# A change to a kernel

A Trainium2 kernel in raw Bass. Each change is traced through the code before it is run; then its result is given, and at the end why.

## The inputs

From the reference program:

~~~python
kernel_name = 'mk_seq_postln_d1_jaxref_r8_4b2c8f'
~~~

The reference program's inputs, by name, type and shape:

~~~text
L0_attn_hidden: float32 [4, 1024, 128]
L0_attn_norm1_w: float32 [128]
L0_attn_norm2_w: float32 [128]
L0_attn_g_wq: float32 [128, 128]
L0_attn_g_kv_down: float32 [128, 32]
L0_attn_g_k_up: float32 [32, 32]
L0_attn_g_v_up: float32 [32, 32]
L0_attn_g_wo: float32 [128, 128]
L0_attn_l_wq: float32 [128, 128]
L0_attn_l_wk: float32 [128, 32]
L0_attn_l_wv: float32 [128, 32]
L0_attn_l_wo: float32 [128, 128]
L0_ffn_sg_w: float32 [256, 128]
L0_ffn_su_w: float32 [256, 128]
L0_ffn_sd_w: float32 [128, 256]
L0_ffn_router_w: float32 [8, 128]
L0_ffn_routing_bias: float32 [8]
L0_ffn_wg: float32 [8, 256, 128]
L0_ffn_wu: float32 [8, 256, 128]
L0_ffn_wd: float32 [8, 128, 256]
~~~

## The kernel

This version passes the check below. Parts that the changes do not touch are left out, as marked.

~~~python
import math
from contextlib import ExitStack
import concourse.bass as bass
from concourse import mybir
F32 = mybir.dt.float32
U32 = mybir.dt.uint32
F16 = mybir.dt.float16
ALU = mybir.AluOpType
ACT = mybir.ActivationFunctionType
AX = mybir.AxisListType
P = 128
D = 128
HEADS = 16
GROUPS = 4
HD = 8
REP = HEADS // GROUPS
# ... lines 17 to 19 left out
TILES = B * TPB
WINDOW = 32
CT = 4
CN = CT * P
CHUNKS = TILES // CT
# ... lines 25 to 27 left out
VW = 32
EXPERTS = 8
# ... lines 30 to 36 left out
LN_EPS = 1e-05
BANK = 512
def nth(steps, name):
    return steps.index(name) + 1
LAYERS = 2
SLOT_COLS = 2 * BANK
RING_SLOTS = 2
PROB_SLOTS = 6
# ... lines 45 to 57 left out
LAST_LOCALS = 4
OUTSIDE = -61440.0
OUTSIDE_GAIN = 2.0 ** 15
POST = 3
LAST_POST = 2
# ... lines 63 to 67 left out
SHARE_TILES = tuple(CT * n for n in SHARE_CHUNKS)
TILES_SO_FAR = tuple(sum(SHARE_TILES[:n + 1]) for n in range(SHARES))
SHARE_FIRST = (0,) + TILES_SO_FAR[:-1]
POSITIONS = 2 * TILES + EXPERTS
SHARE_ENDS = tuple(2 * tiles - EXPERTS for tiles in TILES_SO_FAR[:-1]) + (POSITIONS,)
SHARE_BEGINS = (0,) + SHARE_ENDS[:-1]
SHARE_POSITIONS = tuple(end - begin for begin, end in zip(SHARE_BEGINS, SHARE_ENDS))
# ... lines 75 to 78 left out
LISTS = tuple(EXPERTS * (part + 1) for part in range(SHARES))
# ... lines 80 to 83 left out
ENDS = 16
# ... lines 85 to 107 left out
FIRST_STEP = -29
# ... lines 109 to 142 left out
FILL_PAIRS = [c * CT // 2 + pair for c in FILLED for pair in range(CT // 2)]
# ... lines 144 to 152 left out
class Steps:
    def __init__(self, engine, steps, semaphore, value):
        self.engine, self.steps, self.semaphore, self.value = engine, steps, semaphore, value
    def __call__(self, name, instruction, *operands):
        before = self.value(nth(self.steps, name) - 1)
        if not isinstance(before, int) or before:
            self.engine.wait_ge(self.semaphore, before)
        instruction(*operands).then_inc(self.semaphore, 1)
# ... lines 161 to 175 left out
def choose(dve, st, v, part, p_dve, ranked, stage):
    step = Steps(dve, P_DVE[part], p_dve, lambda n: n)
    tiles, positions, begin, entries = SHARE_TILES[part], SHARE_POSITIONS[part], SHARE_BEGINS[part], LISTS[part]
# ... lines 179 to 182 left out
    prob, is_, place, pick1, others, pick2, picks, slot = (
        v[n][:, 0:tiles, :] for n in ("prob", "is_", "place", "pick1", "others", "pick2", "picks", "slot"))
    top1, first, top2, total, slot1, slot2 = (
# ... lines 186 to 188 left out
    index, marked, table, base = st["index"], st["marked"], st["table"], v["base"]
# ... lines 190 to 207 left out
        step("first1", dve.tensor_reduce, first, place, AX.X, ALU.max)
# ... lines 209 to 224 left out
        for n, shift in enumerate(SHIFTS[part]):
# ... lines 226 to 254 left out
    if stage == "left":
        last_list = part * EXPERTS
        if part:
            if part == FINAL:
                second = ends[0][:, ENDS + EXPERTS:ENDS + 2 * EXPERTS]
# ... lines 260 to 271 left out
        for n, shift in enumerate(END_SHIFTS[part]):
# ... lines 273 to 286 left out
        step("place", dve.scalar_tensor_tensor, block, block, start[:, 0:1], st["numbers"][:, 0:positions], ALU.add, ALU.add)
        step("row", dve.tensor_scalar, st["row_table"][:, of_stage], block, float(P), None, ALU.mult)
        step("owners", dve.tensor_tensor, owners, per_entry(block, EXPERTS), per_position(st["regions"], EXPERTS), ALU.is_ge)
    if stage == "experts":
# ... lines 291 to 293 left out
        if part < FINAL:
# ... lines 295 to 297 left out
            step("newly", dve.tensor_tensor, newly, clipped[:, 1:entries + 1], clipped[:, 0:entries], ALU.subtract)
# ... lines 299 to 302 left out
    if stage == "weights":
        step("total", dve.tensor_tensor, total, top1, top2, ALU.add)
        step("inverse", dve.reciprocal, total, total)
        step("weight2", dve.tensor_tensor, marked[:, of_part, WEIGHT], top2, total, ALU.mult)
        step("gain", dve.tensor_tensor, top1, top1, top2, ALU.subtract)
        step("weight1", dve.tensor_tensor, marked[:, of_part, GAIN_AT], top1, total, ALU.mult)
def slot_order():
    order, step, local = [], FIRST_STEP, iter((1, b, qt) for b in range(B) for qt in range(TPB))
    banks = {}
    def add_local(bank):
        nonlocal step
        tile = next(local)
        step += PAUSES.get(tile, 0)
        order.append((tile, None, None, step))
        banks[tile] = bank
    for j, (b, qt) in enumerate((b, qt) for b in range(B) for qt in range(TPB)):
        start, inside = step, list(LOCAL_INSIDE.get((b, qt), []))
        banks[0, b, qt] = j % 2
        step += PAUSES.get((0, b, qt), 0)
        for kt in [qt] + list(range(qt)):
# ... lines 323 to 326 left out
            for pair in range(2):
                order.append(((0, b, qt), kt, pair, step))
# ... lines 329 to 335 left out
def attention_layers(nc, st):
# ... lines 337 to 340 left out
    chunk_of = {(layer, b, c + t): (layer, b, c) for layer, b, c in CHUNK_ORDER for t in range(SMALL.get((layer, b, c), CT))}
    halves_before = [sum(-(-SMALL.get(chunk, CT) // 2) for chunk in CHUNK_ORDER[:k]) for k in range(len(CHUNK_ORDER) + 1)]
# ... lines 343 to 345 left out
    for n, (tile, kt, pair, step) in enumerate(order):
        if kt is None:
            weighed_in.append((step + BAND_LAG, 0, n, tile, kt))
        elif pair:
# ... lines 350 to 357 left out
    tiles.sort(key=last_step.get)
    QTILES = len(tiles)
# ... lines 360 to 364 left out
    slots = [(position[tile], kt, pair) for tile, kt, pair, _ in order]
# ... lines 366 to 385 left out
    for q in range(QTILES):
        begin = max(last_weighed[q] + (LAST_POST if q >= QTILES - LAST_LOCALS else POST), added_step[-1] + 1 if q else FIRST_STEP)
        project_at[begin] = q
        added_step.append(begin)
    before = {}
    for q in sorted(range(QTILES), key=first_weighed.get):
        before[q] = next((p for p in sorted(range(QTILES), key=first_weighed.get, reverse=True)
# ... lines 393 to 397 left out
    def size_of(chunk):
        return SMALL.get(chunk, CT)
# ... lines 400 to 402 left out
        return PREPARE_SMALL if chunk in SMALL else PREPARE_FIRST if chunk == (0, 0, CT) else PREPARE_LOCAL if chunk[0] else PREPARE
    def stages_beside(starts, route_starts=()):
# ... lines 405 to 408 left out
        for chunk, start in zip(CHUNK_ORDER, starts):
            for when, *stage in table_of(chunk):
                if stage[0] in ("send_values", "spread_keys") and not chunk[0]:
                    continue
                beside.setdefault(start + when, []).append((chunk, *stage))
        return beside
    def banks_of(starts, route_starts=()):
# ... lines 416 to 419 left out
        for s in sorted(beside):
            for chunk, *stage in beside[s]:
                if stage[0] not in SIDE_MOVES:
                    continue
                bank = free_from.index(min(free_from))
# ... lines 425 to 433 left out
    for layer, b, c in CHUNK_ORDER[len(starts):]:
# ... lines 435 to 437 left out
        start = max(starts[-1] + SPACING + START_DELAYS.get((layer, b, c), 0), ready)
# ... lines 439 to 441 left out
    for chunk, start in zip(CHUNK_ORDER, starts):
# ... lines 443 to 452 left out
    for first, entries in ((starts[-1], FILL), (slot_step[N - LAST_LOCALS], FILL_END)):
        for when, *stage in entries:
            fills.setdefault(first + when, []).append(stage)
    STEPS_ALL = range(math.floor(min(beside)), math.ceil(max(max(beside), max(fills), added_step[-1])) + 1)
    ROPE = ["cosine", "sine_even", "sine_odd", "values"]
    NORM = ["head_sum", "head_mean", "head_square", "head_product", "head_factor", "head_scale", "normed"]
    SUM, SPLITS, PAIRINGS = 6, PARTS, 3
    with ExitStack() as ctx:
        def sb(name, shape, dt=F32):
            return ctx.enter_context(nc.sbuf_tensor(name, shape, dt))
        def ps(name, shape, dt=F32):
            return ctx.enter_context(nc.psum_tensor(name, shape, dt))
        def sem(name):
            return st["sem"](name)
# ... lines 467 to 470 left out
        sums = sb("sums", [P, REP, P // VW, VW])
        on = sb("on", [P, P // VW, REP, HD])
# ... lines 473 to 479 left out
        def scores_at(n, at_col, width):
            first = n % RING_SLOTS * SLOT_COLS + at_col
            return ps_s[:, first:first + width]
        def probs_at(n, at_col, width):
            first = n % PROB_SLOTS * SLOT_COLS + at_col
            return prob[:, first:first + width]
# ... lines 486 to 497 left out
        mean, rstd, spare = (sb(n, [P, CT]) for n in ("mean", "rstd", "spare"))
# ... lines 499 to 505 left out
        choice, half, weights = st["choice"], st["half"], st["weights"]
# ... lines 507 to 509 left out
        fill_gates, fill_silus, fill_ups, fill_hiddens, fill_downs, fill_moves, fill_adds = (
            sem(n) for n in ("fill_gates", "fill_silus", "fill_ups", "fill_hiddens", "fill_downs", "fill_moves", "fill_adds"))
        by_head = pairs[:].rearrange("p t s g i d -> p (t s g) i d")
        scored, exped, shut, banded, weighed = (sem(n) for n in ("scored", "exped", "shut", "banded", "weighed"))
        sums_turned, inverses, heads_ready, heads_turned, y_ready, added = (
            sem(n) for n in ("sums_turned", "inverses", "heads_ready", "heads_turned", "y_ready", "added"))
        squared, summed, logged, inverted = (sem(n) for n in ("squared", "summed", "logged", "inverted"))
        xn_ready, xt_turned, xt_ready, projected, rope, roped_ready = (
            sem(n) for n in ("xn_ready", "xt_turned", "xt_ready", "projected", "rope", "roped_ready"))
        head_squared, head_logged, head_inverted, norm, split, paired, turned, parts_out = (
            sem(n) for n in ("head_squared", "head_logged", "head_inverted", "norm", "split", "paired",
                             "turned", "parts_out"))
        values_out, keys_out = (sem(n) for n in ("values_out", "keys_out"))
        rows_cleared = sem("rows_cleared")
        r_loaded, r_dve, r_powered, r_turned, r_moved, r_logits, route_made = (
            sem(n) for n in ("r_loaded", "r_dve", "r_powered", "r_turned", "r_moved", "r_logits",
                             "route_made"))
        p_dve, p_exped, p_ranked = (st[n] for n in ("p_dve", "p_exped", "p_ranked"))
        R_STEPS = (["sum"] + [f"stats{t}" for t in range(CT)] + [f"moments{t}" for t in range(CT)]
                   + ["var_eps"] + [f"token{t}" for t in range(CT)] + ["logit"])
        TOKEN = f"token{CT - 1}"
        values_zeroed, blocks_zeroed, values_cleared, band_made, cleared = (
            sem(n) for n in ("values_zeroed", "blocks_zeroed", "values_cleared", "band_made", "cleared"))
# ... lines 533 to 535 left out
        def rope_value(k, h, name):
            return (halves_before[k] + h) * len(ROPE) + nth(ROPE, name)
        def norm_value(k, name):
            return k * len(NORM) + nth(NORM, name)
# ... lines 540 to 543 left out
        def turn_value(k, j):
            return turns_before(k) + (TURNS - 1, 0, 1).index(j) + 1
        def route_value(k, name):
            return k * len(R_STEPS) + nth(R_STEPS, name)
# ... lines 548 to 556 left out
        def fill_tokens(n):
            first = FILL_PAIRS[n] * 2 % CT
            return routed_tokens(FILL_PAIRS[n] * 2 // CT)[:, first:first + 2, :]
# ... lines 560 to 582 left out
        def at_every_step(attend, stages):
            for s in STEPS_ALL:
                for part, place in zip(attend, PLACES):
                    part(s)
                    for chunk, name, *where in beside.get(s + place, []):
                        if name in stages:
                            stages[name](chunk, chunk_number[chunk], *where)
                for name, n in fills.get(s, []):
# ... lines 591 to 643 left out
        def _(pool):
# ... lines 645 to 647 left out
            def square(chunk, k):
# ... lines 649 to 656 left out
                pool.tensor_tensor(sq[:, 0:size_of(chunk), :], x[:, tiles_of(chunk), :], x[:, tiles_of(chunk), :], ALU.mult
                                   ).then_inc(squared, 1)
                issued(squared, k + 1)
            def scale(chunk, k):
# ... lines 661 to 663 left out
                pool.tensor_tensor(xn[:, 0:n, :], x[:, tiles_of(chunk), :], rstd[:, 0:n].unsqueeze(2).to_broadcast([P, n, D]),
                                   ALU.mult).then_inc(xn_ready, 1)
                issued(xn_ready, k + 1)
            def add(chunk, k):
                cols = slice(0, size_of(chunk) * QK)
                pool.wait_ge(rope, rope_value(k, last_half(chunk), "sine_odd"))
                after(pool, norm, norm_value(k - 1, "normed"))
                pool.tensor_tensor(roped[:, cols], roped[:, cols], tsin[:, cols], ALU.add).then_inc(roped_ready, 1)
                issued(roped_ready, k + 1)
            def square_heads(chunk, k):
# ... lines 674 to 676 left out
                pool.tensor_tensor(sqh[:, cols], roped[:, cols], roped[:, cols], ALU.mult).then_inc(head_squared, 1)
# ... lines 678 to 718 left out
            def repeat_band():
# ... lines 720 to 728 left out
                pool.tensor_scalar(st["outside"], half_band[:], -OUTSIDE, OUTSIDE, ALU.mult, ALU.add).then_inc(band_made, 1)
                pool.tensor_scalar(st["outside_gain"], ident_half[:], OUTSIDE_GAIN, None, ALU.mult).then_inc(band_made, 1)
# ... lines 731 to 743 left out
            def make_route():
                pool.memset(half[:], -0.5).then_inc(route_made, 1)
# ... lines 746 to 758 left out
            def route_power(chunk, k):
                pool.wait_ge(r_dve, route_value(k, "var_eps"))
                pool.tensor_tensor(r_rstd[:], r_rstd[:], half[:, 0:CT], ALU.pow).then_inc(r_powered, 1)
                issued(r_powered, k + 1)
            def send(chunk, k, i):
# ... lines 764 to 770 left out
                pool.indirect_dma_start(
                    st["x_rows"], bass.IndirectOffsetOnAxis(ap=st["index"][:, t, n:n + 1], axis=0), st["marked"][:, t, :], None
                ).then_inc(st["dispatched"][part], 16)
                sent[part] = 16 * (i + 1)
            def fill_hidden(n):
# ... lines 776 to 780 left out
                pool.tensor_tensor(fill_hidden_to[n % FILL_BUFFERS], fill_up_to[n % FILL_BUFFERS], fill_gated_to[n % FILL_BUFFERS],
                                   ALU.mult).then_inc(fill_hiddens, 1)
# ... lines 783 to 808 left out
        def _(act):
            def invert(chunk, k):
# ... lines 811 to 813 left out
                act.activation(rstd[:, of], mean[:, of], ACT.Ln).then_inc(logged, 1)
                act.wait_ge(logged, k + 1)
                act.activation(rstd[:, of], rstd[:, of], ACT.Exp, scale=-0.5).then_inc(inverted, 1)
# ... lines 817 to 867 left out
        def _(dve):
            def refine(value, of, spare, semaphore, done, gain=1.0):
                steps = [(dve.tensor_tensor, spare, value, value, ALU.mult),
                         (dve.tensor_tensor, spare, spare, of, ALU.mult),
                         (dve.tensor_scalar, spare, spare, -0.5 * gain, 1.5 * gain, ALU.mult, ALU.add),
                         (dve.tensor_tensor, value, value, spare, ALU.mult)]
# ... lines 874 to 877 left out
            def sum_squares(chunk, k):
# ... lines 879 to 882 left out
                dve.tensor_scalar(mean[:, of], mean[:, of], 1.0 / D, RMS_EPS, ALU.mult, ALU.add).then_inc(summed, 1)
                if not k:
                    st["fold"]()
            def refine_tokens(chunk, k):
                dve.wait_ge(inverted, k + 1)
                of = slice(0, size_of(chunk))
                refine(rstd[:, of], mean[:, of], spare[:, of], summed, SUM * k + 2)
            def move_tokens(chunk, k):
# ... lines 891 to 897 left out
                dve.tensor_scalar(xt[:, cols], side_tokens(chunk)[:, cols], st["norm_w"][chunk[0]][:], None, ALU.mult
                                  ).then_inc(xt_ready, 1)
            def rotate(chunk, k, h):
# ... lines 901 to 904 left out
                after(dve, norm, norm_value(k - 1, "normed"))
                n = min(2, size_of(chunk) - 2 * h)
                pq = side_projected(chunk, h)[:, 0:n, 0:QK]
                half = pq.rearrange("p t (h i two) -> p t h i two", i=HD // 2, two=2)
# ... lines 909 to 912 left out
                dve.tensor_tensor(roped[:, cols].rearrange("p (t h d) -> p t h d", t=n, d=HD),
                                  pq.rearrange("p t (h d) -> p t h d", d=HD), cs, ALU.mult).then_inc(rope, 1)
                out = tsin[:, cols].rearrange("p (t h i two) -> p t h i two", t=n, i=HD // 2, two=2)
                sn = sin[:, tile:tile + n, :].rearrange("p t (i two) -> p t i two", two=2)
                for to in range(2):
                    dve.tensor_tensor(out[:, :, :, :, to], half[:, :, :, :, 1 - to],
                                      sn[:, :, :, to].unsqueeze(2).to_broadcast([P, n, QK // HD, HD // 2]),
                                      ALU.mult).then_inc(rope, 1)
# ... lines 921 to 931 left out
            def sum_heads(chunk, k):
# ... lines 933 to 936 left out
                dve.tensor_scalar(hs[:, of], hs[:, of], 1.0 / HD, RMS_EPS, ALU.mult, ALU.add).then_inc(norm, 1)
            def normalise(chunk, k):
# ... lines 939 to 943 left out
                dve.tensor_tensor(heads(sqh[:, cols]), heads(roped[:, cols]),
                                  hi[:, 0:n].unsqueeze(2).to_broadcast([P, n, HD]),
                                  ALU.mult).then_inc(norm, 1)
            def split_heads(chunk, k):
                dve.wait_ge(norm, norm_value(k, "normed"))
# ... lines 949 to 952 left out
                dve.tensor_tensor(by_head[:, of, 1, :], heads(sqh[:, cols]), by_head[:, of, 0, :], ALU.subtract
                                  ).then_inc(split, 1)
            def move_parts(chunk, k, j):
# ... lines 956 to 965 left out
                first, width = (c + 2 * j) * P, min(2, size_of(chunk) - 2 * j) * P
                dve.tensor_copy(qs[b % QUERY_BATCHES][:, :, first:first + width], side_parts(chunk, j)[:, :, 0:width]).then_inc(parts_out, 1)
            def turn_sums(q):
                dve.wait_ge(weighed, tile_weighed[q])
                after(dve, heads_ready, globals_before[q])
                dve.transpose(sums[:].rearrange("p r b v -> p (r b v)"), sums_bank(q).rearrange("p r q -> p (r q)")
                              ).then_inc(sums_turned, 1)
            def heads_of(q):
                dve.wait_ge(sums_turned, q + 1)
                inverse = sums_bank(q)[:, 0, 0:REP * P // VW].rearrange("p (r b) -> p r b", r=REP)
                dve.reciprocal(inverse, sums[:, :, :, HD]).then_inc(inverses, 1)
                dve.wait_ge(inverses, globals_before[q] + 1)
                after(dve, heads_turned, q)
                dve.tensor_tensor(on[:].rearrange("p b r d -> p r b d"), sums[:, :, :, 0:HD],
                                  inverse.unsqueeze(3).to_broadcast([P, REP, P // VW, HD]),
                                  ALU.mult).then_inc(heads_ready, 1)
# ... lines 982 to 984 left out
            def local_heads(q):
# ... lines 986 to 991 left out
                dve.tensor_tensor(ot[q % 2][:], values, local_inverse[q % 2][:], ALU.mult).then_inc(heads_turned, 1)
# ... lines 993 to 997 left out
            def band_of(n):
# ... lines 999 to 1001 left out
                dve.tensor_tensor(probs_at(n, 0, SLOT_COLS), probs_at(n, 0, SLOT_COLS), band[:], ALU.mult
# ... lines 1003 to 1019 left out
            def route_step(k):
                return Steps(dve, R_STEPS, r_dve, lambda n, k=k: k * len(R_STEPS) + n)
# ... lines 1022 to 1027 left out
            def route_stats(chunk, k):
                for t in range(CT):
                    route_step(k)(f"stats{t}", dve.bn_stats, r_stats[:, t, :], x[:, tiles_of(chunk).start + t, :])
            def route_moments(chunk, k):
                for t in range(CT):
                    route_step(k)(f"moments{t}", dve.bn_aggr, r_moments[:, t, :], r_stats[:, t, :])
                route_step(k)("var_eps", dve.tensor_scalar, r_rstd[:], r_moments[:, :, 1], LN_EPS, None, ALU.add)
            def route_token(chunk, k):
                dve.wait_ge(r_powered, k + 1)
                for t in range(CT):
                    of = x[:, tiles_of(chunk).start + t, :]
                    route_step(k)(f"token{t}", dve.tensor_scalar, of, of, r_moments[:, t, 0:1], r_rstd[:, t:t + 1],
                                  ALU.subtract, ALU.mult)
            def route_bias(chunk, k):
# ... lines 1042 to 1045 left out
                first = k * CT - SHARE_FIRST[part]
                route_step(k)("logit", dve.tensor_tensor, choice["logits"][part][:, first:first + CT, :], side_logits(chunk),
# ... lines 1048 to 1063 left out
        def _(pe, experts):
            side_free = [None] * SIDES
            open_tiles, weighed_locals = [], []
            def warm(*place):
                products, bank = WARM.get(place, (0, None))
# ... lines 1069 to 1137 left out
            def score(n):
                warm("score", n)
                q, kt, pair = slots[n]
                layer, b, qt = tiles[q]
                chunk = chunk_of[tiles[q]]
                if qt == chunk[2] and (kt == qt and pair == 0 or kt is None):
# ... lines 1144 to 1149 left out
                if layer:
# ... lines 1151 to 1160 left out
                    for m, (kb, at_query, width, at_col) in enumerate(blocks):
                        first = qt * P + at_query
                        last = pe.matmul(scores_at(n, at_col, REP * width).rearrange("p (r q) -> p r q", r=REP),
                                         kd[b % 2][:, kb, :], qs[b % QUERY_BATCHES][:, :, first:first + width],
# ... lines 1165 to 1167 left out
                for j in range(2):
                    g = 2 * pair + j
# ... lines 1170 to 1257 left out
            def attend_sums(s):
                for w in weigh_at.get(s, []):
# ... lines 1260 to 1264 left out
        st.update(added=added, exped=exped, fill_adds=fill_adds, attended=QTILES, scored=N)
        return streams
PAIRS = POSITIONS // 2
SHARE_PAIRS = tuple(end // 2 for end in SHARE_ENDS)
# ... lines 1269 to 1272 left out
SEQUENCE = [step for m in range(PAIRS + 1) for step in [("shared", j) for j, after in SHARED_AFTER.items() if after == m]
            + [("routed", m)] * (m < PAIRS)]
ROUTED_AT = {m: n for n, (kind, m) in enumerate(SEQUENCE) if kind == "routed"}
SHARED_AT = {j: n for n, (kind, j) in enumerate(SEQUENCE) if kind == "shared"}
EARLY_MARKS = {0: -1, 4: 5, 8: 7}
MARKED_AT = {EARLY_MARKS.get(m, ROUTED_AT[m] + 1): m // GROUP for m in range(0, PAIRS, GROUP)}
LATE_WORK = {0: ['sum', 'stats0'], 1: ['stats1', 'stats2', 'stats3', 'stats4'], 2: ['stats5', 'stats6', 'stats7', 'moments0', 'moments1', 'moments2'], 3: ['moments3', 'moments4', 'moments5', 'moments6', 'moments7', 'var_eps']}
# ... lines 1280 to 1284 left out
FINAL_SENDS = 13
POWER_AT = 0
PICK_AT = {1: {'blocks': 6, 'left': 6, 'ends': 7, 'starts': 7, 'past': 8, 'leaps': 8, 'rows': 8, 'experts': 9}, 2: {'prob': 10, 'first': 11, 'second': 12, 'third': 12, 'weights': 13, 'totals': 14, 'scan': 14, 'slots': 14, 'slot1': 14, 'slot2': 14, 'blocks': 15, 'left': 16, 'ends': 17, 'starts': 20, 'past': 20, 'leaps': 21, 'rows': 21, 'experts': 23}}
TURN_AT = {c: SHARED_AT[c * CT // 2] - 3 for c in range(LATE) if c not in FILLED} | {
    c: LATE_TURNS[c - LATE] for c in range(LATE, CHUNKS)}
# ... lines 1290 to 1307 stand in the diff
    with ExitStack() as ctx:
        def sb(name, shape, dt=F32):
            return ctx.enter_context(nc.sbuf_tensor(name, shape, dt))
        def ps(name, shape, dt=F32):
            return ctx.enter_context(nc.psum_tensor(name, shape, dt))
        def sem(name):
            return st["sem"](name)
# ... lines 1315 to 1325 left out
        acc = sb("acc", [P, TILES, D])
        chosen_y = [sb(f"chosen_y{f}", [P, CT, 2, D]) for f in range(CHUNKS)]
        result = [sb(f"result{p}", [P, CT, D]) for p in range(RESULTS)]
        stats = [sb(f"stats{f}", [P, CT, 6]) for f in range(CHUNKS)]
        moments = [sb(f"moments{f}", [P, CT, 2]) for f in range(CHUNKS)]
        rstd, shift = ([sb(f"{n}{f}", [P, CT]) for f in range(CHUNKS)] for n in ("rstd", "shift"))
# ... lines 1332 to 1338 left out
        x_loaded, l_dve, l_powered, l_tokens, l_logits = (
            sem(n) for n in ("x_loaded", "l_dve", "l_powered", "l_tokens", "l_logits"))
        p_dve, p_exped, p_ranked = (st[n] for n in ("p_dve", "p_exped", "p_ranked"))
        marks_read = sem("marks_read")
        y_sent = [sem(f"y_sent{part}") for part in range(SHARES)]
        rows_turned, rows_moved, tokens_turned, tokens_moved = (
            sem(n) for n in ("rows_turned", "rows_moved", "tokens_turned", "tokens_moved"))
        gates, silus, hiddens, downs, y_out, weights_copied = (
# ... lines 1347 to 1352 stand in the diff
        def after(engine, semaphore, value):
            if value > 0:
                engine.wait_ge(semaphore, value)
        def part_of(m):
            return sum(m >= end for end in SHARE_PAIRS)
        def sent_of(m):
# ... lines 1359 to 1364 stand in the diff
            return ps_gu[n % 2][:, 0]
        def up(n):
            return ps_gu[n % 2][:, 1]
        def turned_at(step):
            return [c for c, when in TURN_AT.items() if when == step]
        TURNED = sorted(TURN_AT, key=TURN_AT.get)
        streams = {}
        @of_engine(streams, "sync")
        def _(sp):
            sp.dma_start(x_in[:], st["hidden_tiles"][:, late, :]).then_inc(x_loaded, 16)
            def load_chosen(part):
# ... lines 1376 to 1382 stand in the diff
                    after(sp, p_dve[part_of(m)], picked(part_of(m), "row"))
                    sp.load(row_at, st["row_table"][0:1, 2 * m:2 * (m + GROUP)])
                    first_rows = [sp.snap(r, min_val=0, max_val=(X_BLOCKS - 1) * P) for r in row_at]
                if m in SHARE_PAIRS:
                    sp.wait_ge(dispatched[part_of(m)], 16 * 2 * SHARE_TILES[part_of(m)])
                after(sp, rows_turned, m - RING + 1)
                after(sp, marks_read, len(MARKS) * ((m - RING) // GROUP + 1))
                for t in range(2):
                    sp.dma_start(rows[:, m % RING, t, :], x_rows[bass.ds(first_rows[2 * (m % GROUP) + t], P), :]
# ... lines 1392 to 1399 stand in the diff
                pool.wait_ge(l_dve, nth(LATE_STEPS, "var_eps"))
                pool.tensor_tensor(l_rstd[:], l_rstd[:], st["half"][:], ALU.pow).then_inc(l_powered, 1)
            def dispatch():
                pool.wait_ge(p_dve[FINAL], picked(FINAL, "index2"))
                pool.wait_ge(l_tokens, LATE_TILES)
                for t in range(SHARE_FIRST[FINAL], TILES):
                    for k in range(2):
                        pool.indirect_dma_start(
                            x_rows, bass.IndirectOffsetOnAxis(ap=index[:, t, k:k + 1], axis=0), st["marked"][:, t, :], None
                        ).then_inc(dispatched[FINAL], 16)
            def send_y(m):
                pool.wait_ge(y_out, ROUTED_AT[m] + 1)
                for t in range(2):
                    pool.indirect_dma_start(
# ... lines 1414 to 1421 stand in the diff
                    pool.indirect_dma_start(
                        x_rows, bass.IndirectOffsetOnAxis(ap=index[:, t, k:k + 1], axis=0), st["marked"][:, t, :], None
                    ).then_inc(dispatched[1], 16)
            dispatch_rest()
            for m in range(PAIRS):
                if m == POWER_AT:
                    late_power()
                if m == FINAL_SENDS:
                    dispatch()
                for f in [f for f in results if POWER_BEFORE.get(f) == m]:
                    power(f)
# ... lines 1433 to 1438 stand in the diff
            copied_at = [[act.alloc_register(f"copied{s}_{k}") for k in range(2 * GROUP)] for s in range(2)]
            weights_at = {}
            def silu(n):
                act.wait_ge(gates, n + 1)
# ... lines 1443 to 1449 left out
            def move_tokens(c):
                act.wait_ge(tokens_turned, TURNED.index(c) + 1)
                act.activation(tokens_t[:, chunk(c), :], ps_x[:], ACT.Copy).then_inc(tokens_moved, 1)
            def copy_weights(m):
# ... lines 1454 to 1460 left out
                if m >= 2:
                    act.wait_ge(gates, ROUTED_AT[m - 2] + 1)
                for t, e in enumerate(weights_at[m]):
                    act.activation(expert_weights[m % 2][:, t, :], weights[:, bass.ds(e, 2 * FF)], ACT.Copy
# ... lines 1465 to 1476 stand in the diff
                                   scale=rstd[f][:, t:t + 1]).then_inc(f_result, 1)
            def late_tokens(begin, end):
                act.wait_ge(l_dve, nth(LATE_STEPS, "shift"))
                for t in range(begin, end):
# ... lines 1481 to 1485 left out
            for step in STEPS:
# ... lines 1487 to 1492 left out
                    late_tokens(*LATE_TOKENS[step])
                for c in turned_at(step):
                    move_tokens(c)
                if step == LATE_EXP_AT:
# ... lines 1497 to 1503 stand in the diff
            def late_step():
                return Steps(dve, LATE_STEPS, l_dve, lambda n: n)
            def late_step_of(name):
                step = late_step()
# ... lines 1508 to 1510 left out
                elif name == "var_eps":
                    step(name, dve.tensor_scalar, l_rstd[:], l_moments[:, :, 1], LN_EPS, None, ALU.add)
                else:
                    t = int(name[-1])
                    if name.startswith("stats"):
                        step(name, dve.bn_stats, l_stats[:, t, :], x[:, LATE * CT + t, :])
# ... lines 1517 to 1525 stand in the diff
                    step(f"moments{t}", dve.bn_aggr, moments[f][:, t, :], stats[f][:, t, :])
            def multiply(n):
                dve.wait_ge(silus, n + 1)
                after(dve, downs, n - 1)
                to = hidden_t[n % 2][:].rearrange("p f t n -> p (f t n)")
                dve.tensor_tensor(to, up(n), gated[n % 2][:], ALU.mult).then_inc(hiddens, 1)
            def move_y(n):
                dve.wait_ge(downs, n + 1)
                kind, m = SEQUENCE[n]
                if kind == "routed":
                    dve.wait_ge(marks_read, len(MARKS) * (m // GROUP + 1))
                    dve.tensor_tensor(y[m][:], ps_y[n % 2][:], of_weight[:, m, :].unsqueeze(2).to_broadcast([P, 2, D]), ALU.mult
                                      ).then_inc(y_out, 1)
                    return
                pair = slice(2 * m, 2 * m + 2)
                dve.tensor_tensor(acc[:, pair, :], x[:, pair, :], ps_y[n % 2][:], ALU.add).then_inc(y_out, 1)
            def read_marks(g):
                pairs = slice(g * GROUP, (g + 1) * GROUP)
                step = Steps(dve, MARKS, marks_read, lambda n: g * len(MARKS) + n)
# ... lines 1545 to 1549 left out
                of = rows[:, g * GROUP % RING:g * GROUP % RING + GROUP, :, :]
                step("is_first", dve.tensor_tensor, is_first[:], of[:, :, :, FIRST_EXPERT],
                     choice["expert"][:, 2 * g * GROUP:2 * (g + 1) * GROUP].rearrange("p (m t) -> p m t", t=2), ALU.is_equal)
                step("to_row", dve.scalar_tensor_tensor, to_row[:, pairs, :], is_first[:], -1.0, of[:, :, :, TO_ROW], ALU.mult,
# ... lines 1554 to 1564 stand in the diff
            for n in (-1, *STEPS):
                if 0 <= n < len(SEQUENCE):
                    multiply(n)
                if n in MARKED_AT:
                    read_marks(MARKED_AT[n])
                if 0 <= n - LAST < len(SEQUENCE):
# ... lines 1571 to 1576 stand in the diff
                    late_step_of(name)
                if n == LATE_SHIFT:
                    dve.wait_ge(l_powered, 1)
                    late_step()("shift", dve.scalar_tensor_tensor, l_shift[:], l_moments[:, :, 0], -1.0, l_rstd[:], ALU.mult, ALU.mult)
                if n == LOGITS_AT:
# ... lines 1582 to 1588 left out
                        dve.wait_ge(p_ranked[part], 1)
                    choose(dve, st, choice, part, p_dve[part], [ps_r[:, 1 + k] for k in range(2)], stage)
                for f in [f for f, when in GATHERED_AT.items() if when == n]:
                    combine(f, n)
                for f in results:
# ... lines 1594 to 1601 stand in the diff
            weights_at, side_moved = {}, {}
            def side_free():
                for semaphore, value in side_moved.values():
                    pe.wait_ge(semaphore, value)
            def load_weights(m):
# ... lines 1607 to 1612 left out
            def gate_up(n):
# ... lines 1614 to 1617 left out
                else:
                    pe.wait_ge(tokens_moved, TURNED.index(2 * m // CT) + 1)
# ... lines 1620 to 1636 left out
            def turn_tokens(c):
                side_free()
                side_moved["tokens"] = (tokens_moved, TURNED.index(c) + 1)
# ... lines 1640 to 1642 left out
            def down(n):
                kind, m = SEQUENCE[n]
                pe.wait_ge(hiddens, n + 1)
                after(pe, y_out, n - 1)
# ... lines 1647 to 1660 left out
            for n in STEPS:
# ... lines 1662 to 1669 left out
                for part in [part for part, at in PICK_AT.items() if at.get("weights", -2) + 1 == n]:
# ... lines 1671 to 1674 left out
                if n == LOGITS_AT:
                    pe.wait_ge(tokens_moved, TURNED.index(CHUNKS - 1) + 1)
# ... lines 1677 to 1687 left out
def setup_phase(nc, ins, st):
    with ExitStack() as ctx:
        down_t, up = st["down_t"], st["up"]
        ps_w = ctx.enter_context(nc.psum_tensor("ps_w", [P, 2 * KV], F32))
        latent_loaded, made = (st["sem"](n) for n in ("latent_loaded", "made"))
        folded = st["folded"]
        streams = {}
        first = [
# ... lines 1696 to 1701 left out
        second = [
# ... lines 1703 to 1709 left out
        def _(sp):
# ... lines 1711 to 1714 left out
            for to, of in second:
                sp.dma_start(to, of).then_inc(st["local_loaded"], 16)
        @of_engine(streams, "scalar")
        def _(act):
            for n, (to, of) in enumerate(first):
# ... lines 1720 to 1748 left out
def program(nc, ins, out):
    with ExitStack() as ctx:
        def sb(name, shape, dt=F32):
            return ctx.enter_context(nc.sbuf_tensor(name, shape, dt))
        st = {
            "sem": lambda name: ctx.enter_context(nc.semaphore(name)),
# ... lines 1755 to 1767 left out
        st.update(down_t=folding[0:32, 0:D], up=folding[0:32, D:D + 2 * KV], outside_gain=folding[:, 0:P // 2].bitcast(F16),
                  outside=folding[:, P // 2:P // 2 + KEYS].bitcast(F16), folded=ctx.enter_context(nc.semaphore("folded")))
        st.update(
            weights=sb("weights", [P, (1 + EXPERTS) * WEIGHTS]),
            constants=sb("constants", [P, CONSTANTS]),
            **{n: [ctx.enter_context(nc.semaphore(f"{n}{part}")) for part in range(SHARES)] for n in ("p_dve", "p_exped", "p_ranked")},
            expert_ins=ins, global_loaded=ctx.enter_context(nc.semaphore("global_loaded")),
            x_second=ctx.enter_context(nc.semaphore("x_second")), local_loaded=ctx.enter_context(nc.semaphore("local_loaded")), x_loaded=[ctx.enter_context(nc.semaphore(f"x_in_batch{b}")) for b in range(B)],
            choice=choice_tiles(sb), half=sb("half", [P, SHARE_TILES[FINAL]]),
            x=st["marked"][:, :, 0:D], ids=sb("ids", [P, TILES]), index=sb("index", [P, TILES, 2], U32),
# ... lines 1778 to 1787 left out
        st.update(rank=views["rank"], numbers=views["numbers"], regions=views["regions"], first_slots=views["first_slots"],
                  origins=[views["origins"], views["origins_twice"], views["origins_thrice"]],
                  multiples=views["multiples"].rearrange("p (e m) -> p e m", e=EXPERTS))
        st.update(rows=sb("rows", [P, RING, 2, ROW]),
                  rows_loaded=[ctx.enter_context(nc.semaphore(f"rows_loaded{p}")) for p in range(RING)])
# ... lines 1793 to 1839 left out
def kernel(**inputs):
# ... lines 1841 to 1878 left out
    return run_bass_kernel_spmd(nc, [arrays], core_ids=[0]).results[0]["out"]
~~~

## The check

Each version is built for the chip and then run in the instruction-level simulator with its race detector on. The run must end, and the outputs must be finite and agree with the reference within bounds. A version can fail by a data race, a semaphore race, a deadlock, NaN or inf, wrong values, a read of memory that it has not written, or a refusal by the build. The simulator fills memory that was never written with NaN and refuses most reads of bytes that still belong to an earlier tile.

## Change 1, to the kernel above

~~~diff
--- before.py
+++ after.py
@@ -1290,18 +1290,24 @@
 GATHERED_AT = {0: 35, 1: 36, 3: 38, 2: 39, 4: 41, 5: 43, 6: 47, 7: 49}
 LAST = 1
 AHEAD = 2
-END_AT = {0: (36, 36), 1: (37, 37), 3: (39, 40), 2: (40, 41), 4: (42, 44), 5: (44, 44), 6: (48, 48), 7: (50, 50)}
+END_AT = {0: (36, 36), 1: (37, 37), 3: (39, 40), 2: (40, 41), 4: (42, 44), 5: (44, 44), 6: (48, 48), 7: (49, 50)}
 SHIFT_AT = {0: 39, 1: 40, 3: 43, 2: 43, 4: 45, 5: 45, 6: 50, 7: 51}
 POWER_BEFORE = {0: 28, 1: 30, 3: 32, 2: 33}
 RESULTS = 4
+CLOSING = CHUNKS - 1
+HALVED = CHUNKS - 2
 STEPS = range(0, len(SEQUENCE) + 7)
 def expert_phase(nc, ins, out, st):
     x, ident, weights, choice = (st[k] for k in ("x", "ident", "weights", "choice"))
     index, table, x_rows, dispatched = (st[k] for k in ("index", "table", "x_rows", "dispatched"))
     late = slice(LATE * CT, CHUNKS * CT)
     MARKS = ["is_first", "to_row", "gain", "weight"]
-    END = (["first", "second"] + [f"{name}{t}" for pair in range(CT // 2) for name in ("stats", "moments")
-                                  for t in range(2 * pair, 2 * pair + 2)] + ["var_eps", "shift"])
+    def end_names(f):
+        sums = {CLOSING: [], HALVED: ["first0", "second0", "first1", "second1"]}.get(f, ["first", "second"])
+        return sums + [f"{name}{t}" for pair in range(CT // 2) for name in ("stats", "moments")
+                       for t in range(2 * pair, 2 * pair + 2)] + (["shift"] if f != CLOSING else [])
+    END = [end_names(f) for f in range(CHUNKS)]
+    LAST_MOMENTS = f"moments{CT - 1}"
     LATE_TILES = (CHUNKS - LATE) * CT
     LATE_STEPS = (["sum"] + [f"stats{t}" for t in range(LATE_TILES)] + [f"moments{t}" for t in range(LATE_TILES)]
                   + ["var_eps", "shift", "logit"])
@@ -1347,6 +1353,7 @@
             sem(n) for n in ("gates", "silus", "hiddens", "downs", "y_out", "weights_copied"))
         chosen = [sem(f"chosen{f}") for f in range(CHUNKS)]
         f_dve = [sem(f"f_dve{f}") for f in range(CHUNKS)]
+        closing_sums, halved = sem("closing_sums"), sem("halved")
         f_rstd, f_result, out_stored = sem("f_rstd"), sem("f_result"), [sem(f"out_stored{p}") for p in range(RESULTS)]
         results = sorted(SHIFT_AT, key=SHIFT_AT.get)
         powers = results
@@ -1359,6 +1366,10 @@
             return sum(m >= end for end in SENT_PAIRS)
         def chunk(c):
             return slice(c * CT, (c + 1) * CT)
+        def store(queue, f, begin, end):
+            place = results.index(f) % RESULTS
+            queue.dma_start(out.rearrange("b (t p) d -> p (b t) d", p=P)[:, f * CT + begin:f * CT + end, :],
+                            result[place][:, begin:end, :]).then_inc(out_stored[place], 16)
         def routed(n):
             return SEQUENCE[n][0] == "routed"
         def gate(n):
@@ -1376,7 +1387,11 @@
                 sp.wait_ge(y_sent[part], 16 * 2 * sum(sent_of(m) == part for m in range(PAIRS)))
                 for f in [f for f in GATHERED_AT if SHARE_FIRST[part] <= f * CT < TILES_SO_FAR[part]]:
                     of = y_rows[2 * f * CN:2 * (f + 1) * CN, :].rearrange("(t p k) d -> p t k d", p=P, k=2)
-                    sp.dma_start(chosen_y[f][:], of).then_inc(chosen[f], 16)
+                    if f == HALVED:
+                        sp.dma_start(chosen_y[f][:, 0:2], of[:, 0:2]).then_inc(chosen[f], 16)
+                        sp.dma_start(chosen_y[f][:, 2:CT], of[:, 2:CT]).then_inc(halved, 16)
+                    else:
+                        sp.dma_start(chosen_y[f][:], of).then_inc(chosen[f], 16)
             row_at = [sp.alloc_register(f"row{k}") for k in range(2 * GROUP)]
             for m in range(RING, PAIRS):
                 if m % GROUP == 0:
@@ -1392,8 +1407,10 @@
                                  ).then_inc(rows_loaded[m % RING], 16)
             for part in range(SHARES):
                 load_chosen(part)
+            sp.wait_ge(f_result, CT * CHUNKS)
+            store(sp, CLOSING, 2, CT)
             for p in range(RESULTS):
-                sp.wait_ge(out_stored[p], 16 * CHUNKS // RESULTS)
+                sp.wait_ge(out_stored[p], 16 * (CHUNKS // RESULTS + (p == results.index(CLOSING) % RESULTS)))
         @of_engine(streams, "gpsimd")
         def _(pool):
             def late_power():
@@ -1414,8 +1431,15 @@
                         y_rows, bass.IndirectOffsetOnAxis(ap=to_row[:, m, t:t + 1], axis=0), y[m][:, t, :], None
                     ).then_inc(y_sent[sent_of(m)], 16)
             def power(f):
-                pool.wait_ge(f_dve[f], nth(END, "var_eps"))
-                pool.tensor_tensor(rstd[f][:], rstd[f][:], st["half"][:, 0:CT], ALU.pow).then_inc(f_rstd, 1)
+                pool.wait_ge(f_dve[f], nth(END[f], LAST_MOMENTS))
+                pool.tensor_scalar(rstd[f][:], moments[f][:, :, 1], LN_EPS, -0.5, ALU.add, ALU.pow).then_inc(f_rstd, 1)
+            def sum_closing():
+                of = acc[:, chunk(CLOSING), :]
+                pool.wait_ge(chosen[CLOSING], 16)
+                pool.wait_ge(y_out, SHARED_AT[2 * CLOSING + 1] + 1)
+                pool.tensor_tensor(of, of, chosen_y[CLOSING][:, :, 0, :], ALU.add).then_inc(closing_sums, 1)
+                pool.wait_ge(closing_sums, 1)
+                pool.tensor_tensor(of, of, chosen_y[CLOSING][:, :, 1, :], ALU.add).then_inc(closing_sums, 1)
             def dispatch_rest():
                 for i in range(SENT_INSIDE, 2 * SHARE_TILES[1]):
                     t, k = SHARE_FIRST[1] + i // 2, i % 2
@@ -1433,6 +1457,8 @@
                 send_y(m)
             for f in results:
                 if f not in POWER_BEFORE:
+                    if f == HALVED:
+                        sum_closing()
                     power(f)
         @of_engine(streams, "scalar")
         def _(act):
@@ -1465,12 +1491,11 @@
                                    ).then_inc(weights_copied, 1)
             def store_result(f):
                 place = results.index(f)
-                act.wait_ge(f_result, CT * (place + 1))
-                act.dma_start(out.rearrange("b (t p) d -> p (b t) d", p=P)[:, chunk(f), :], result[place % RESULTS][:]
-                              ).then_inc(out_stored[place % RESULTS], 16)
+                act.wait_ge(f_result, CT * (place + 1) if f != CLOSING else CT * place + 2)
+                store(act, f, 0, CT if f != CLOSING else 2)
             def normed(f):
                 place = results.index(f)
-                act.wait_ge(f_dve[f], nth(END, "shift"))
+                act.wait_ge(f_dve[f], nth(END[f], "shift"))
                 after(act, out_stored[place % RESULTS], 16 * (place // RESULTS))
                 for t in range(CT):
                     act.activation(result[place % RESULTS][:, t, :], acc[:, f * CT + t, :], ACT.Identity, bias=shift[f][:, t:t + 1],
@@ -1497,7 +1522,8 @@
                     act.wait_ge(l_dve, nth(LATE_STEPS, "logit"))
                     act.activation(choice["logits"][FINAL][:], choice["logits"][FINAL][:], ACT.Exp, scale=-1.0).then_inc(p_exped[FINAL], 1)
                 for f in [f for f in results if SHIFT_AT[f] + 1 == step]:
-                    normed(f)
+                    if f != CLOSING:
+                        normed(f)
                     store_result(f)
         @of_engine(streams, "vector")
         def _(dve):
@@ -1517,9 +1543,11 @@
                     else:
                         step(name, dve.bn_aggr, l_moments[:, t, :], l_stats[:, t, :])
             def end_step(f):
-                return Steps(dve, END, f_dve[f], lambda n: n)
+                return Steps(dve, END[f], f_dve[f], lambda n: n)
             def end_pair(f, pair):
                 step = end_step(f)
+                if f == CLOSING and not pair:
+                    dve.wait_ge(closing_sums, 2)
                 for t in range(2 * pair, 2 * pair + 2):
                     step(f"stats{t}", dve.bn_stats, stats[f][:, t, :], acc[:, f * CT + t, :])
                 for t in range(2 * pair, 2 * pair + 2):
@@ -1554,11 +1582,27 @@
                      ALU.add)
                 step("gain", dve.tensor_tensor, is_first[:], is_first[:], of[:, :, :, GAIN_AT], ALU.mult)
                 step("weight", dve.tensor_tensor, of_weight[:, pairs, :], is_first[:], of[:, :, :, WEIGHT], ALU.add)
+            def close(f):
+                place = results.index(f)
+                dve.wait_ge(out_stored[place % RESULTS], 16 * (place // RESULTS))
+                for t in range(CT):
+                    dve.tensor_scalar(result[place % RESULTS][:, t, :], acc[:, f * CT + t, :], moments[f][:, t, 0:1], rstd[f][:, t:t + 1],
+                                      ALU.subtract, ALU.mult).then_inc(f_result, 1)
             def combine(f, n):
+                if f == CLOSING:
+                    return
                 step = end_step(f)
                 dve.wait_ge(chosen[f], 16)
                 if f not in FILLED:
                     dve.wait_ge(y_out, SHARED_AT[2 * f + 1] + 1)
+                if f == HALVED:
+                    for part in range(2):
+                        if part:
+                            dve.wait_ge(halved, 16)
+                        of, of_chosen = acc[:, f * CT + 2 * part:f * CT + 2 * part + 2, :], chosen_y[f][:, 2 * part:2 * part + 2]
+                        step(f"first{part}", dve.tensor_tensor, of, of, of_chosen[:, :, 0, :], ALU.add)
+                        step(f"second{part}", dve.tensor_tensor, of, of, of_chosen[:, :, 1, :], ALU.add)
+                    return
                 step("first", dve.tensor_tensor, acc[:, chunk(f), :], (x if f in FILLED else acc)[:, chunk(f), :],
                      chosen_y[f][:, :, 0, :], ALU.add)
                 step("second", dve.tensor_tensor, acc[:, chunk(f), :], acc[:, chunk(f), :], chosen_y[f][:, :, 1, :], ALU.add)
@@ -1571,6 +1615,9 @@
                     move_y(n - LAST)
                 for f in [f for f in results if SHIFT_AT[f] == n]:
                     dve.wait_ge(f_rstd, powers.index(f) + 1)
+                    if f == CLOSING:
+                        close(f)
+                        continue
                     end_step(f)("shift", dve.scalar_tensor_tensor, shift[f][:], moments[f][:, :, 0], -1.0, rstd[f][:], ALU.mult,
                                 ALU.mult)
                 for name in LATE_WORK.get(n, []):
@@ -1594,8 +1641,6 @@
                     for pair in range(CT // 2):
                         if END_AT[f][pair] == n:
                             end_pair(f, pair)
-                    if END_AT[f][1] == n:
-                        end_step(f)("var_eps", dve.tensor_scalar, rstd[f][:], moments[f][:, :, 1], LN_EPS, None, ALU.add)
         @of_engine(streams, "tensor")
         def _(pe):
             ahead = [[pe.alloc_register(f"ahead{s}_{k}") for k in range(2 * GROUP)] for s in range(2)]
~~~

### Trace

1. The hunks in order.
- Constants and lists: `END_AT[7]` becomes (49, 50). `CLOSING` = 7 and `HALVED` = 6. `END` becomes one list per chunk, with no `var_eps`. Chunk 7 has no sums and no `shift`; chunk 6 has four sum steps.
- Semaphores: `closing_sums` and `halved` are added.
- `store(queue, f, begin, end)`: DMA from `result[place]` to `out`, adding 16 to `out_stored[place]`.
- SP: the `chosen_y[6]` load is split in two. The SP queue stores tiles 2 and 3 of chunk 7 and raises the final `out_stored` count.
- GpSimd: `power` is one `tensor_scalar` with add and pow. `sum_closing` adds both `chosen_y[7]` planes into `acc`.
- ScalarE: `store_result` stores only tiles 0 and 1 of chunk 7, and `normed(7)` is dropped.
- VectorE: `end_pair(7, 0)` waits on `closing_sums`. `close` writes `result[3]` and increments `f_result`. `combine` returns early for 7 and halves 6. The `var_eps` step goes.

2. Order of results. `sorted(SHIFT_AT, key=SHIFT_AT.get)` is stable over the keys 0, 1, 3, 2, 4, 5, 6, 7 with steps 39, 40, 43, 43, 45, 45, 50, 51. Places 0 to 7 are therefore chunks 0, 1, 3, 2, 4, 5, 6, 7. Chunk 6 has place 6 and slot 2; chunk 7 has place 7 and slot 3.

3. Does the final `out_stored` count add up? Slot 3 receives 16 for chunk 2, 16 from ScalarE's half of chunk 7 and 16 from SP's half, or 48. The wait is `16 * (8 // 4 + 1)` = 48. The other slots receive 32 and are waited at 32. All of these are full totals, as the Trainium skill asks of DMA semaphores (DMA page). Both halves of chunk 7 go out only after `close`, whose wait of 16 can thus be met only by chunk 2's store.

4. Split load of chunk 6. Tiles 0:2 add 16 to `chosen[6]` and tiles 2:4 add 16 to `halved`. `combine` waits `chosen[f]` 16, then `halved` 16 before part 1. Each in-flight load has its own semaphore. The operands are [P, 2, D] on both sides. The steps first0, second0, first1, second1 match the order of `END[6]`, so `Steps` waits 0, 1, 2, 3.

5. Who writes what `power` reads? It waits `nth(END[f], LAST_MOMENTS)`. For chunk 7 that is 8: stats0, stats1, moments0, moments1, then the same for tiles 2 and 3. Each step waits for the one before, so 8 implies all moments have completed. `rstd[f]` is now written from `moments[f][:, :, 1]`, so the removed `var_eps` leaves nothing unwritten. Both operands are in SBUF, and the kernel already uses two-op `tensor_scalar` and `ALU.pow` on this engine. The Trainium skill does not say whether that pairing is refused; nothing printed points to a refusal.

6. `sum_closing`. It waits `chosen[7]` 16 and the `y_out` value of shared pair 15, which covers the last VectorE write of those `acc` columns. The second add waits `closing_sums` 1. VectorE waits 2 before stats0 of chunk 7. `combine(7)` returns, so no other engine adds into the same columns. Chunk 7's presence in `FILLED` would matter, but that list is left out; the old `combine` called the same `SHARED_AT` expression only for unfilled chunks, and late chunks all have token turns in `TURN_AT`.

7. Can this deadlock? GpSimd runs power(4), power(5), sum_closing, power(6), power(7). `sum_closing` depends on SP's load, which follows all `y_sent` increments; those sends precede it on GpSimd. VectorE finishes chunk 6's moments at 48 and blocks at 49 only for `closing_sums`. `f_rstd` 7 for the shift at 50 comes after that. power(7) needs the moments from 49 and 50, and `close` at 51 needs `f_rstd` 8. ScalarE waits only on values produced by these. No cycle appears.

8. `close` operands. `moments[7][:, t, 0:1]` and `rstd[7][:, t:t+1]` are both F32 [P, 1] scalars. `f_rstd` 8 follows completion of the moments and covers the power write. `out_stored[3]` ≥ 16 covers chunk 2's store out of `result[3]`. The new VectorE writes are ordered with the old reader.

9. Counting `f_result`. Previously ScalarE alone incremented it, 4 per chunk. Now ScalarE contributes 28, for places 0 to 6, and VectorE contributes 4 in `close`: `ALU.subtract, ALU.mult).then_inc(f_result, 1)`. The last three waits are 28 for storing chunk 6 (`CT * (place + 1)`), 30 for ScalarE's half of chunk 7, and 32 on SP.
- Wait 32: the full total, sound.
- Wait 30: ScalarE can give at most 28, so at least two VectorE increments are included; tiles 0 and 1 are complete in queue order. The data is covered, though the mix of increments meeting it may vary.
- Wait 28: must it mean all 28 of ScalarE's? Only if VectorE's four cannot arrive first.

10. Following that question. At step 50 VectorE issues `shift` for chunk 6, then `end_pair(7, 1)`. At 51 it waits `f_rstd` 8 and `out_stored[3]` 16, then runs the four `close` operations. ScalarE at 51 waits `f_dve[6]` for `shift` and `out_stored[2]` 16, issues four activations into `result[2]`, then waits `f_result` 28. `f_rstd` 8 comes from GpSimd, which waits only on VectorE's moments of chunk 7. `out_stored[3]` 16 comes from chunk 2's store, issued around step 44. Neither contains `normed(6)`. No printed wait places `close` after those four activations.

11. A concrete schedule: ScalarE has completed 24 increments by place 5 and is held up on chunk 6. VectorE passes both waits and adds 4, giving 28. ScalarE has issued its activations for chunk 6, and the wait of 28 is met with some or all of them incomplete. `store(act, 6, 0, 4)` then reads `result[2]` while it is being written. ScalarE issue order does not save this: the DMA needs completed writes, and its wait is the only completion guard. Two completed activations plus two `close` increments also meet 28.

12. How likely is that in time? After `shift(6)`, VectorE still runs two stats and two moments, with waits, and GpSimd one pow, before `close`; ScalarE needs four 128-column activations at about 0.3 µs each. The two chains are of comparable length, so ordinary timing may produce correct bytes. The ambiguity remains: the wait of 28 can be met by different increments from two unordered engines, which a semaphore-race detector is there to report.

13. Weighing. Load split, pow, GpSimd sums, store totals and progress all close. The fault is the shared `f_result`: VectorE's increments are unordered with ScalarE's last four and with the wait of 28. Wrong bytes from `result[2]` would be its consequence and need the unfavourable timing, while the semaphore ambiguity exists on every schedule. The forecast is a semaphore race at chunk 6's store, with some chance that the detector accepts the order that actually occurs.

Verdict before the run: it fails with a semaphore race (chance of passing: 24 in 100).

### Result

The version was refused by the build.

~~~text
AssertionError: tensor_scalar on nc.gpsimd: op0=add and op1=pow must each be one of bypass, add, subtract, mult, max, min, is_equal, is_gt, is_ge, is_le, is_lt, the Pool engine's TENSOR_SCALAR op set (neuron-cc: NCC_IXCG966 "Instruction engine check failed (Pool)"; a bit-vector op pair is a Vector-engine-only form there, NCC_IBIR766). not_equal and the bit-vector ops run on nc.vector.tensor_scalar; divide, pow, mod and abs_max on neither engine's tensor_scalar
  line 1856, in program: @block.gpsimd
  line 1860, in _: experts["gpsimd"](pool)
  line 1456, in _: power(f)
  line 1435, in power: pool.tensor_scalar(rstd[f][:], moments[f][:, :, 1], LN_EPS, -0.5, ALU.add, ALU.pow).then_inc(f_rstd, 1)
~~~

## Trying a fix

The build refuses `power`: on `nc.gpsimd`, `tensor_scalar` has `op0=add`, `op1=pow`, and `pow` is outside the listed Pool operations. The new `pool.tensor_scalar(..., LN_EPS, -0.5, ALU.add, ALU.pow)` caused this; step 5 accepted it. The old `tensor_tensor` with `half` did run `pow` there. A repair can supply the epsilon add, its completion, then that form. Keeping the add on GpSimd preserves the removal of `var_eps` from VectorE; `eps_added` orders the two instructions. `late_power` and `route_power` already use `tensor_tensor`, so no other printed place has the slip. The patch also mends the separate fault of steps 9 to 11: VectorE's four `f_result` increments can help meet ScalarE's wait of 28. `closed` counts `close` alone, to 2 for ScalarE and 4 for SP.

~~~diff
--- before.py
+++ after.py
@@ -1354,5 +1354,5 @@
         chosen = [sem(f"chosen{f}") for f in range(CHUNKS)]
         f_dve = [sem(f"f_dve{f}") for f in range(CHUNKS)]
-        closing_sums, halved = sem("closing_sums"), sem("halved")
+        closing_sums, halved, eps_added, closed = (sem(n) for n in ("closing_sums", "halved", "eps_added", "closed"))
         f_rstd, f_result, out_stored = sem("f_rstd"), sem("f_result"), [sem(f"out_stored{p}") for p in range(RESULTS)]
         results = sorted(SHIFT_AT, key=SHIFT_AT.get)
@@ -1408,5 +1408,5 @@
             for part in range(SHARES):
                 load_chosen(part)
-            sp.wait_ge(f_result, CT * CHUNKS)
+            sp.wait_ge(closed, CT)
             store(sp, CLOSING, 2, CT)
             for p in range(RESULTS):
@@ -1433,5 +1433,7 @@
             def power(f):
                 pool.wait_ge(f_dve[f], nth(END[f], LAST_MOMENTS))
-                pool.tensor_scalar(rstd[f][:], moments[f][:, :, 1], LN_EPS, -0.5, ALU.add, ALU.pow).then_inc(f_rstd, 1)
+                pool.tensor_scalar(rstd[f][:], moments[f][:, :, 1], LN_EPS, None, ALU.add).then_inc(eps_added, 1)
+                pool.wait_ge(eps_added, powers.index(f) + 1)
+                pool.tensor_tensor(rstd[f][:], rstd[f][:], st["half"][:, 0:CT], ALU.pow).then_inc(f_rstd, 1)
             def sum_closing():
                 of = acc[:, chunk(CLOSING), :]
@@ -1492,5 +1494,8 @@
             def store_result(f):
                 place = results.index(f)
-                act.wait_ge(f_result, CT * (place + 1) if f != CLOSING else CT * place + 2)
+                if f == CLOSING:
+                    act.wait_ge(closed, 2)
+                else:
+                    act.wait_ge(f_result, CT * (place + 1))
                 store(act, f, 0, CT if f != CLOSING else 2)
             def normed(f):
@@ -1588,5 +1593,5 @@
                 for t in range(CT):
                     dve.tensor_scalar(result[place % RESULTS][:, t, :], acc[:, f * CT + t, :], moments[f][:, t, 0:1], rstd[f][:, t:t + 1],
-                                      ALU.subtract, ALU.mult).then_inc(f_result, 1)
+                                      ALU.subtract, ALU.mult).then_inc(closed, 1)
             def combine(f, n):
                 if f == CLOSING:
~~~

GpSimd now gets only the single add and the `tensor_tensor` power form that passed before, with a completion wait between them. The powers follow the order of `results`, so `eps_added` reaches each awaited count. `f_result` is ScalarE's alone and `closed` VectorE's alone, which removes the ambiguous 28. The two new semaphores need room among the 256 on the core, of which some are reserved, and left-out lines, likely `FILLED`, could still hide a fault. These risks look moderate. Chance of passing: 83 in 100.

The patched version passed the check.

The run confirms that the refusal is gone and that the patched version passes; it was not run on a chip. The patch cures the build fault by putting the power back into a `tensor_tensor`, with the add alone in a `tensor_scalar`; the `closed` hunks have no part in the refusal. It gives up the fusion, at the price of one more GpSimd instruction and wait per chunk. The add could instead return to VectorE, where the removed `var_eps` line had it. The `closed` hunks were not tested alone, so no run proves that they were needed.

## Why change 1 failed

The rule comes from the message: each op of a `tensor_scalar` on `nc.gpsimd` must belong to the listed set, whatever the other op is. The assertion is raised while the GpSimd stream is being built, before any semaphore or schedule matters. Before the change two instructions protected these lines: VectorE's `var_eps`, with the add alone, and GpSimd's `tensor_tensor` against `st["half"]`, filled with -0.5.

On a chip. The build refuses this version, so no program exists and nothing reaches a chip.

The trace in hindsight. Step 5 went wrong. It said "the kernel already uses two-op `tensor_scalar` and `ALU.pow` on this engine" and closed with "nothing printed points to a refusal". Two legal halves were taken as proof of the pair. Every printed `ALU.pow` on GpSimd before the change is in a `tensor_tensor` with the `half` tile, and the printed GpSimd `tensor_scalar` calls use only `mult` and `add`. A tile holding -0.5 is an odd expense if an immediate were allowed. That was a visible warning, though the exact op set is only in the message.

Steps 9 to 11 named a second fault, the shared `f_result`. The code bears out that its increments are unordered, but no run shows how the checker treats them: the failing version was never built, and the patched version counts `close` on `closed`.

Step 12's "comparable length" rested on no sum, and its 0.3 µs per activation is the Trainium skill's figure for immediate scale and bias (ScalarE page); `normed` passes both as [P, 1] operands, at about 0.09 µs more each. Step 13 ranked the semaphore race first, although a build refusal precedes any race, and it repeated step 5's error by listing `pow` among the parts that close.

To carry over. When a change puts an op into a `tensor_scalar`, alone or fused with another, check each op for that instruction on that engine; `ALU.pow` accepted in GpSimd's `tensor_tensor` says nothing of its `tensor_scalar`.
